# A change to a kernel

A Trainium2 kernel in Tile. Each change is traced through the code before it is run; then its result is given, and at the end why.

## The inputs

From the reference program:

~~~python
kernel_name = 'mk_prb_d1_jaxref_r8_d2275f'
_drawn_inputs = setup_inputs
def setup_inputs(seed: int=0):
    np.random.seed(seed)
    _w = jnp.asarray
    def _L0_attn_setup():
        import jax, jax.numpy as jnp
        import numpy as np
        B, S, E, H = (2, 256, 128, 8)
        DH = E // H
        F = DH // 2
        key = jax.random.key(seed)
        ks = jax.random.split(key, 7)
        sc = E ** (-0.5)
        return {'x': jax.random.normal(ks[0], (B, S, E), dtype=jnp.float32), 'Wq': jax.random.normal(ks[1], (E, E), dtype=jnp.float32) * sc, 'Wk': jax.random.normal(ks[2], (E, E), dtype=jnp.float32) * sc, 'Wv': jax.random.normal(ks[3], (E, E), dtype=jnp.float32) * sc, 'norm_w': jnp.ones((H, DH), dtype=jnp.float32), 'Wo': jax.random.normal(ks[4], (E, E), dtype=jnp.float32) * sc, 'bo': jnp.zeros((E,), dtype=jnp.float32), 'diff_weight': jnp.float32(0.2)}
    _L0_attn_in = _L0_attn_setup()
    def _L0_ffn_setup():
        import jax, jax.numpy as jnp
        import numpy as np
        D_MODEL, FF_DIM = (128, 256)
        N_SHARED, N_ROUTED, TOP_K = (1, 8, 2)
        BATCH, SEQ = (2, 256)
        key = jax.random.key(seed)
        ks = jax.random.split(key, 8)
        init = lambda k, shape: jax.random.normal(k, shape, jnp.float32) * 0.02
        x = jax.random.normal(ks[0], (BATCH, SEQ, D_MODEL), jnp.float32)
        Wg = init(ks[1], (D_MODEL, N_ROUTED))
        Ws1 = init(ks[2], (D_MODEL, FF_DIM))
        Ws3 = init(ks[3], (D_MODEL, FF_DIM))
        Ws2 = init(ks[4], (FF_DIM, D_MODEL))
        We1 = init(ks[5], (N_ROUTED, D_MODEL, FF_DIM))
        We3 = init(ks[6], (N_ROUTED, D_MODEL, FF_DIM))
        We2 = init(ks[7], (N_ROUTED, FF_DIM, D_MODEL))
        return {'x': x, 'Wg': Wg, 'Ws1': Ws1, 'Ws3': Ws3, 'Ws2': Ws2, 'We1': We1, 'We3': We3, 'We2': We2}
    _L0_ffn_in = _L0_ffn_setup()
    _d = {'L0_attn_x': _L0_attn_in['x'], 'L0_attn_Wq': _L0_attn_in['Wq'], 'L0_attn_Wk': _L0_attn_in['Wk'], 'L0_attn_Wv': _L0_attn_in['Wv'], 'L0_attn_norm_w': _L0_attn_in['norm_w'], 'L0_attn_Wo': _L0_attn_in['Wo'], 'L0_attn_bo': _L0_attn_in['bo'], 'L0_attn_diff_weight': _L0_attn_in['diff_weight'], 'L0_ffn_Wg': _L0_ffn_in['Wg'], 'L0_ffn_Ws1': _L0_ffn_in['Ws1'], 'L0_ffn_Ws3': _L0_ffn_in['Ws3'], 'L0_ffn_Ws2': _L0_ffn_in['Ws2'], 'L0_ffn_We1': _L0_ffn_in['We1'], 'L0_ffn_We3': _L0_ffn_in['We3'], 'L0_ffn_We2': _L0_ffn_in['We2']}
    _x0 = _d['L0_attn_x']
    _d['L0_attn_x'] = jax.random.normal(jax.random.fold_in(jax.random.key(seed), 1), (8, 512, 128), dtype=_x0.dtype)
    del _x0
    return _d
def setup_inputs(seed=0):
    import zlib
    import numpy as np
    out = dict(_drawn_inputs(seed))
    spreads = {'L0_attn_norm_w': (1.0, 0.2), 'L0_attn_bo': (0.0, 0.1)}
    factors = {'L0_ffn_Wg': 8.0,
     'L0_ffn_Ws1': 8.0,
     'L0_ffn_Ws3': 8.0,
     'L0_ffn_Ws2': 8.0,
     'L0_ffn_We1': 8.0,
     'L0_ffn_We3': 8.0,
     'L0_ffn_We2': 8.0}
    for name, (base, spread) in spreads.items():
        noise = np.random.default_rng([zlib.crc32(name.encode()), seed]).standard_normal(out[name].shape)
        drawn = base * np.exp(spread * noise) if base else spread * noise
        out[name] = jnp.asarray(drawn.astype(out[name].dtype))
    for name, factor in factors.items():
        out[name] = (out[name] * factor).astype(out[name].dtype)
    return out
~~~

## The kernel

This version passes the check below.

~~~python
from contextlib import ExitStack
import concourse.bass as bass
import concourse.tile as tile
from concourse import mybir
from concourse.ap import dram_disjoint_views
from concourse.masks import make_identity, make_upper_triangular
from concourse._compat import with_exitstack
F32 = mybir.dt.float32
F32R = mybir.dt.float32r
AF = mybir.ActivationFunctionType
ALU = mybir.AluOpType
AX = mybir.AxisListType
PSUM = bass.MemoryType.PSUM
P = 128
H, DH, F = 8, 16, 8
LN_EPS = 1e-05
RMS_EPS = 1.1920928955078125e-07
TOP_K, N_SHARED = 2, 1
HH = 2 * H
STACK = 4 * F
SHIFT = STACK
@with_exitstack
def kernel_body(
    ctx: ExitStack,
    tc: tile.TileContext,
    x: bass.AP,
    Wq: bass.AP,
    Wk: bass.AP,
    Wv: bass.AP,
    norm_w: bass.AP,
    Wo: bass.AP,
    bo: bass.AP,
    diff_weight: bass.AP,
    Wg: bass.AP,
    Ws1: bass.AP,
    Ws3: bass.AP,
    Ws2: bass.AP,
    We1: bass.AP,
    We3: bass.AP,
    We2: bass.AP,
    out: bass.AP,
):
    nc = tc.nc
    B, S, E = x.shape
    NT = S // P
    NE, _, FF = We1.shape
    NF = FF // P
    OUT_SCALE = 0.5 / (N_SHARED + TOP_K)
    TILES = B * NT
    BLOCKS = TOP_K * TILES + NE
    QUAD = 4
    QUADS = BLOCKS // QUAD
    assert BLOCKS % QUAD == 0
    const = ctx.enter_context(tc.tile_pool(name="const", bufs=1))
    p1 = ctx.enter_context(tc.tile_pool(name="p1", bufs=1))
    p2 = ctx.enter_context(tc.tile_pool(name="p2", bufs=2))
    p3 = ctx.enter_context(tc.tile_pool(name="p3", bufs=3))
    p4 = ctx.enter_context(tc.tile_pool(name="p4", bufs=4))
    p8 = ctx.enter_context(tc.tile_pool(name="p8", bufs=8))
    p9 = ctx.enter_context(tc.tile_pool(name="p9", bufs=9))
    ps_1 = ctx.enter_context(tc.tile_pool(name="ps_1", bufs=1, space=PSUM))
    ps_3 = ctx.enter_context(tc.tile_pool(name="ps_3", bufs=3, space=PSUM))
    dram = ctx.enter_context(tc.tile_pool(name="dram", bufs=1, space=bass.MemoryType.DRAM))
    def small_psum(name):
        return ps_3.tile([P, S], F32, tag="mm", name=name)
    def load_x(b, name):
        xt = p9.tile([P, NT, E], F32, tag="x", name=f"{name}_{b}")
        nc.sync.dma_start(out=xt, in_=x[b].rearrange("(p t) e -> p t e", t=NT))
        return xt
    ident = const.tile([P, P], F32, name="ident")
    make_identity(nc, ident)
    minus_half = const.tile([P, NT], F32, name="minus_half")
    nc.gpsimd.memset(minus_half, -0.5)
    zeros = const.tile([P, E], F32, name="zeros")
    nc.gpsimd.memset(zeros, 0.0)
    ones = const.tile([P, TILES * NE], F32, name="ones")
    nc.gpsimd.memset(ones, 1.0)
    xn = {0: load_x(0, "xn")}
    w_raw = const.tile([P, 4, E], F32, name="w_raw")
    for i, w in enumerate((Wq, Wk, Wv, Wo)):
        nc.sync.dma_start(out=w_raw[:, i, :], in_=w)
    wg = const.tile([P, NE], F32, name="wg")
    nc.sync.dma_start(out=wg, in_=Wg)
    LONG = H * S
    plain = {}
    for name, source in (("noughts", zeros), ("units", ones)):
        t = plain[name] = dram.tile([2, LONG], F32, name=name)
        half = P // 2
        nc.scalar.dma_start(
            out=t.rearrange("a (p e) -> (a p) e", e=LONG // half), in_=source[:, : LONG // half]
        )
    for b in range(1, B):
        xn[b] = load_x(b, "xn")
    dw = const.tile([P, 1], F32, name="dw")
    nc.sync.dma_start(out=dw, in_=diff_weight.partition_broadcast(P))
    nw = const.tile([P, 1], F32, name="nw")
    nc.sync.dma_start(out=nw, in_=norm_w.rearrange("h (e o) -> (h e) o", o=1))
    bo_b = const.tile([P, E], F32, name="bo_b")
    nc.sync.dma_start(out=bo_b, in_=bo.partition_broadcast(P))
    s1 = const.tile([P, FF], F32, name="s1")
    nc.sync.dma_start(out=s1, in_=Ws1)
    s3 = const.tile([P, FF], F32, name="s3")
    nc.sync.dma_start(out=s3, in_=Ws3)
    s2 = const.tile([P, NF, E], F32, name="s2")
    nc.sync.dma_start(out=s2, in_=Ws2.rearrange("(c p) d -> p c d", p=P))
    WIDE = 2 * FF + NF * E
    experts = dram.tile([NE * P, WIDE], F32, name="experts")
    slots_in = dram.tile([BLOCKS * P, E], F32, name="slots_in")
    slots_out = dram.tile([BLOCKS * P, E], F32, name="slots_out")
    rev = const.tile([P, NE], F32, name="rev")
    for e in range(NE):
        nc.gpsimd.memset(rev[:, e : e + 1], float(NE - e))
    vals = []
    qst = []
    kst = []
    for i in range(2):
        v = const.tile([P, NT, H, 32], F32, name=f"vals{i}")
        nc.gpsimd.memset(v, 1.0)
        vals.append(v)
        qst.append(const.tile([P, H, S], F32R, name=f"qst{i}"))
        kst.append(const.tile([P, H, S], F32R, name=f"kst{i}"))
    def fill(dst, half, source, queue):
        queue.dma_start(
            out=dst[64 * half + SHIFT : 64 * half + SHIFT + 2]
            .bitcast(F32)
            .rearrange("p u s -> p (u s)"),
            in_=plain[source],
        )
    for dst in kst:
        for half in range(2):
            fill(dst, half, "units", nc.scalar)
    state = {b: {} for b in range(B)}
    gate = const.tile([P, TILES, NE], F32, name="gate")
    def norm(b):
        xt = xn[b]
        stats = p2.tile([P, NT, 6], F32, tag="stats", name=f"stats_{b}")
        both = p2.tile([P, NT, 2], F32, tag="both", name=f"both_{b}")
        for t in range(NT):
            nc.vector.bn_stats(stats[:, t, :], xt[:, t, :])
            nc.vector.bn_aggr(both[:, t, :], stats[:, t, :])
        rstd = p2.tile([P, NT], F32, tag="rstd", name=f"rstd_{b}")
        nc.vector.tensor_scalar(rstd, both[:, :, 1], LN_EPS, None, ALU.add)
        nc.gpsimd.tensor_tensor(rstd, rstd, minus_half, ALU.pow)
        engine = nc.vector if b < B // 2 else nc.gpsimd
        for t in range(NT):
            engine.tensor_scalar(
                xt[:, t, :], xt[:, t, :], both[:, t, 0:1], rstd[:, t : t + 1], ALU.subtract, ALU.mult
            )
    def turn(b):
        px = small_psum(f"px_{b}")
        for t in range(NT):
            nc.tensor.transpose(px[:, t * P : (t + 1) * P], xn[b][:, t, :], ident)
        xnT = p3.tile([P, S], F32, tag="xnT", name=f"xnT_{b}")
        nc.scalar.copy(xnT, px)
        return xnT
    def gates():
        pg = ps_1.tile([P, TILES * NE], F32, tag="av", name="pg")
        for b in range(B):
            xnT = state[b]["xnT"] if b == 0 else turn(b)
            for t in range(NT):
                i = b * NT + t
                nc.tensor.matmul(
                    pg[:, i * NE : (i + 1) * NE],
                    xnT[:, t * P : (t + 1) * P],
                    wg,
                    start=True,
                    stop=True,
                )
        nc.scalar.activation(gate.rearrange("p t e -> p (t e)"), pg, AF.Exp, scale=-1.0)
    share = const.tile([P, TOP_K, TILES], F32, name="share")
    place = const.tile([P, TOP_K, TILES], mybir.dt.uint32, name="place")
    weights_at = const.tile([P, BLOCKS], mybir.dt.uint32, name="weights_at")
    def route():
        wide = [P, TILES, NE]
        def temp(name, shape=wide):
            return const.tile(shape, F32, name=name)
        nc.vector.tensor_scalar(gate, gate, 1.0, None, ALU.add)
        nc.vector.reciprocal(gate, gate)
        rest, at = temp("rest"), temp("at")
        picked = temp("picked", [P, TOP_K, TILES, NE])
        first = temp("first", [P, TILES])
        left = gate
        for k in range(TOP_K):
            top = share[:, k, :]
            nc.vector.tensor_reduce(top, left, AX.X, ALU.max)
            nc.vector.tensor_tensor(at, left, top.unsqueeze(2).to_broadcast(wide), ALU.is_equal)
            nc.vector.tensor_tensor(at, at, rev.unsqueeze(1).to_broadcast(wide), ALU.mult)
            nc.vector.tensor_reduce(first, at, AX.X, ALU.max)
            nc.vector.tensor_tensor(
                picked[:, k], at, first.unsqueeze(2).to_broadcast(wide), ALU.is_equal
            )
            if k == 0:
                nc.vector.scalar_tensor_tensor(rest, picked[:, 0], -2.0, gate, ALU.mult, ALU.add)
                left = rest
        nc.vector.tensor_tensor(at, picked[:, 0], picked[:, 1], ALU.add)
        yield
        flat = at.rearrange("p t e -> p (t e)")
        pc = small_psum("pc")
        n = TILES * NE
        nc.tensor.matmul(pc[:, :n], before, flat, start=True, stop=True)
        nc.tensor.matmul(pc[:, n : 2 * n], ones[:, :P], flat, start=True, stop=True)
        total = temp("total", [P, TILES])
        nc.vector.tensor_tensor(total, share[:, 0, :], share[:, 1, :], ALU.add)
        nc.vector.reciprocal(total, total)
        for k in range(TOP_K):
            nc.vector.scalar_tensor_tensor(
                share[:, k, :], share[:, k, :], OUT_SCALE, total, ALU.mult, ALU.mult
            )
        yield
        counts = temp("counts", [P, NE, TILES])
        nc.vector.tensor_copy(
            counts, pc[:, n : 2 * n].rearrange("p (t e) -> p e t", e=NE)
        )
        ends = p2.tile([P, NE, TILES], F32, tag="h", name="ends")
        nc.vector.tensor_tensor_scan(
            ends.rearrange("p e t -> p (e t)"),
            ones,
            counts.rearrange("p e t -> p (e t)"),
            0.0,
            ALU.mult,
            ALU.add,
        )
        nc.vector.tensor_tensor(counts, ends, counts, ALU.subtract)
        begin = temp("begin", [P, NE])
        nc.vector.tensor_copy(begin, counts[:, :, 0])
        count = temp("count", [P, NE])
        nc.vector.tensor_tensor(count, ends[:, :, TILES - 1], begin, ALU.subtract)
        steps = temp("steps", [P, TILES])
        nc.vector.tensor_scalar(steps, numbers[:, :TILES], float(P), None, ALU.mult)
        full = rest.rearrange("p t e -> p (t e)").rearrange("p (e t) -> p e t", e=NE)
        nc.vector.tensor_tensor(
            full,
            count.unsqueeze(2).to_broadcast([P, NE, TILES]),
            steps.unsqueeze(1).to_broadcast([P, NE, TILES]),
            ALU.is_gt,
        )
        used = temp("used", [P, NE])
        nc.vector.tensor_reduce(used, full, AX.X, ALU.add)
        behind = temp("behind", [P, NE])
        nc.vector.tensor_tensor_scan(behind, ones[:, :NE], used, 0.0, ALU.mult, ALU.add)
        yield
        past = p2.tile([P, BLOCKS, NE - 1], F32, tag="th", name="past")
        nc.vector.tensor_tensor(
            past,
            numbers.unsqueeze(2).to_broadcast([P, BLOCKS, NE - 1]),
            behind[:, : NE - 1].unsqueeze(1).to_broadcast([P, BLOCKS, NE - 1]),
            ALU.is_ge,
        )
        owner = temp("owner", [P, BLOCKS])
        nc.vector.tensor_reduce(owner, past, AX.X, ALU.add)
        nc.vector.tensor_scalar(owner, owner, float(P), row, ALU.mult, ALU.add)
        nc.vector.tensor_copy(weights_at, owner)
        nc.vector.tensor_tensor(behind, behind, used, ALU.subtract)
        nc.vector.scalar_tensor_tensor(behind, behind, float(P), begin, ALU.mult, ALU.subtract)
        nc.vector.tensor_tensor(
            counts, counts, behind.unsqueeze(2).to_broadcast([P, NE, TILES]), ALU.add
        )
        nc.vector.tensor_tensor(
            at,
            counts.rearrange("p e t -> p t e"),
            pc[:, :n].rearrange("p (t e) -> p t e", e=NE),
            ALU.add,
        )
        for k in range(TOP_K):
            nc.vector.tensor_tensor(picked[:, k], picked[:, k], at, ALU.mult)
            nc.vector.tensor_reduce(first, picked[:, k], AX.X, ALU.add)
            nc.vector.tensor_copy(place[:, k, :], first)
        yield
    def scatter():
        views = dram_disjoint_views(slots_in[:, :], TOP_K * TILES)
        for b in range(B):
            for t in range(NT):
                for k in range(TOP_K):
                    i = b * NT + t
                    nc.gpsimd.indirect_dma_start(
                        out=views[k * TILES + i],
                        out_offset=bass.IndirectOffsetOnAxis(ap=place[:, k, i : i + 1], axis=0),
                        in_=xn[b][:, t, :],
                        in_offset=None,
                    )
                yield
    blocks = {}
    def prepare_dram():
        nc.gpsimd.dma_start(
            out=slots_in.rearrange("(p n) e -> p n e", p=P),
            in_=zeros.unsqueeze(1).to_broadcast([P, BLOCKS, E]),
        )
        nc.gpsimd.dma_start(out=experts[:, 0:FF], in_=We1.rearrange("e p f -> (e p) f"))
        nc.gpsimd.dma_start(out=experts[:, FF : 2 * FF], in_=We3.rearrange("e p f -> (e p) f"))
        wide = experts.rearrange("(e p) f -> e p f", p=P)
        for c in range(NF):
            nc.gpsimd.dma_start(
                out=wide[:, :, 2 * FF + c * E : 2 * FF + (c + 1) * E],
                in_=We2[:, c * P : (c + 1) * P, :],
            )
    def fetch(q):
        xq = p2.tile([P, QUAD, E], F32, tag="xq", name=f"xq_{q}")
        nc.sync.dma_start(
            out=xq,
            in_=slots_in[q * QUAD * P : (q + 1) * QUAD * P, :].rearrange("(n p) e -> p n e", p=P),
        )
        ws = []
        for n in range(QUAD):
            w = p8.tile([P, WIDE], F32, tag="w", name=f"w_{q}_{n}")
            j = q * QUAD + n
            nc.gpsimd.indirect_dma_start(
                out=w,
                out_offset=None,
                in_=experts[:, :],
                in_offset=bass.IndirectOffsetOnAxis(ap=weights_at[:, j : j + 1], axis=0),
            )
            ws.append(w)
        blocks[q] = xq, ws
        yield
    def swiglu(ph, pl, tag, name):
        th = p2.tile([P, S], F32, tag="th", name=f"th_{name}")
        nc.scalar.activation(th, ph, AF.Tanh, scale=0.5)
        h = p2.tile([P, S], F32, tag=tag, name=f"h_{name}")
        nc.vector.scalar_tensor_tensor(th, th, 1.0, ph, ALU.add, ALU.mult)
        nc.vector.tensor_tensor(h, th, pl, ALU.mult)
        return h
    def expert(q):
        xq, ws = blocks.pop(q)
        px = small_psum(f"pxq_{q}")
        for n in range(QUAD):
            nc.tensor.transpose(px[:, n * P : (n + 1) * P], xq[:, n, :], ident)
        xT = p2.tile([P, S], F32, tag="xT", name=f"xT_{q}")
        nc.scalar.copy(xT, px)
        yield
        hs = []
        for c in range(NF):
            pair = []
            for i in range(2):
                ph = small_psum(f"ph_{q}_{c}_{i}")
                for n in range(QUAD):
                    ns = slice(n * P, (n + 1) * P)
                    f = i * FF + c * P
                    nc.tensor.matmul(
                        ph[:, ns], ws[n][:, f : f + P], xT[:, ns], start=True, stop=True
                    )
                pair.append(ph)
                if i == 0:
                    yield
            hs.append(swiglu(*pair, "h", f"{q}_{c}"))
            yield
        py = small_psum(f"py_{q}")
        for n in range(QUAD):
            ns = slice(n * P, (n + 1) * P)
            for c in range(NF):
                f = 2 * FF + c * E
                nc.tensor.matmul(
                    py[:, ns], hs[c][:, ns], ws[n][:, f : f + E], start=(c == 0), stop=(c == NF - 1)
                )
        y = p2.tile([P, QUAD, E], F32, tag="y", name=f"y_{q}")
        nc.scalar.copy(y.rearrange("p n e -> p (n e)"), py)
        nc.sync.dma_start(
            out=slots_out[q * QUAD * P : (q + 1) * QUAD * P, :].rearrange("(n p) e -> p n e", p=P),
            in_=y,
        )
        yield
    def settle(b):
        st = state[b]
        st["sums"] = st.get("sums", 0) + 1
        if st["sums"] == 2:
            nc.sync.dma_start(out=out[b].rearrange("(p t) e -> p t e", t=NT), in_=st["r"])
            del state[b]
    def residual(b):
        st = state[b]
        r = st["r"] = load_x(b, "r")
        nc.gpsimd.tensor_tensor(r, r, bo_b.unsqueeze(1).to_broadcast([P, NT, E]), ALU.add)
        yield
    def combine(b):
        r = state[b]["r"]
        for t in range(NT):
            for k in range(TOP_K):
                i = b * NT + t
                y = p8.tile([P, E], F32, tag="yg", name=f"yg_{b}_{t}_{k}")
                nc.gpsimd.indirect_dma_start(
                    out=y,
                    out_offset=None,
                    in_=slots_out[:, :],
                    in_offset=bass.IndirectOffsetOnAxis(ap=place[:, k, i : i + 1], axis=0),
                )
                nc.vector.scalar_tensor_tensor(
                    r[:, t, :], y, share[:, k, i : i + 1], r[:, t, :], ALU.mult, ALU.add
                )
            yield
        settle(b)
    def prepare(b):
        st = state[b]
        xnT = st["xnT"] = turn(b)
        yield
        for i in range(2):
            pq = small_psum(f"pq_{b}_{i}")
            nc.tensor.matmul(
                pq, w_c[:, i].rearrange("p i f u -> p (i f u)"), xnT, start=True, stop=True
            )
            upper = p1.tile([P, S], F32R, tag=f"upper{i}", name=f"upper_{b}_{i}")
            nc.scalar.copy(upper, pq)
            lower = p1.tile([P, S], F32R, tag=f"lower{i}", name=f"lower_{b}_{i}")
            nc.vector.tensor_tensor(lower, pq, upper.bitcast(F32), ALU.subtract)
            st[i] = upper, lower
            yield
    def place_rows(b):
        st = state[b]
        q, k = qst[b % 2], kst[b % 2]
        for half in range(2):
            fill(q, half, "noughts", nc.sync)
        for part, s in ((0, 0), (0, 1), (1, 0), (1, 1)):
            for i, dst, row_of in ((0, q, 2 * part + s), (1, k, part + 2 * s)):
                for half in range(2):
                    queue = nc.scalar if b == 0 and i else nc.sync
                    queue.dma_start(
                        out=dst[64 * half + row_of : 64 * half + STACK : 4].bitcast(F32),
                        in_=st[i][part][64 * half : 64 * half + 64, :].bitcast(F32),
                    )
        pv = small_psum(f"pv_{b}")
        xnT = st["xnT"]
        for t in range(NT):
            nc.tensor.matmul(
                pv[:, t * P : (t + 1) * P],
                xnT[:, t * P : (t + 1) * P],
                w_t[:, 0, :],
                start=True,
                stop=True,
            )
        nc.scalar.copy(
            vals[b % 2].rearrange("p t h e -> p (t h) e")[:, :, 0:DH],
            pv.rearrange("p (n e) -> p n e", e=DH),
        )
        yield
    ROWS = [slice(64 * i, 64 * i + SHIFT + 2) for i in range(2)]
    def maxima(b, w):
        q, k = qst[b % 2], kst[b % 2]
        most = p2.tile([P, NT, 2, 2], F32, tag="most", name=f"most_{b}_{w}")
        for u in range(2):
            for t in range(NT):
                free = (b, w) == (0, 0) or (b, w, u) == (0, 1, 0)
                tag = "sc" if free and t % 2 else "mx"
                sc = ps_1.tile([P, 2, S], F32, tag=tag, name=f"mx_{b}_{w}_{u}_{t}")
                for i in range(2):
                    nc.tensor.matmul(
                        sc[:, i, :],
                        q[ROWS[i], 2 * w + u, t * P : (t + 1) * P],
                        k[ROWS[i], 2 * w + u, :],
                        start=True,
                        stop=True,
                    )
                nc.vector.tensor_reduce(most[:, t, u, :], sc, AX.X, ALU.max, negate=True)
                yield
        parts = p2.tile([P, 2, 2, 2, NT], F32, tag="parts", name=f"parts_{b}_{w}")
        for i in range(2):
            m = most[:, :, :, i].rearrange("p t u -> p u t")
            nc.vector.tensor_copy(parts[:, i, 0].bitcast(F32R), m)
            nc.vector.tensor_tensor(parts[:, i, 1], m, parts[:, i, 0], ALU.subtract)
        n = 2 * 2 * 2 * NT
        state[b]["parts", w] = parts.rearrange("p i l u t -> p (i l u t)"), n
    def shift(b, w):
        q = qst[b % 2]
        parts, n = state[b].pop(("parts", w))
        pm = small_psum(f"pm_{b}_{w}")
        nc.tensor.transpose(pm[:n, :P], parts, ident)
        rows = p2.tile([n, P], F32, tag="rows", name=f"rows_{b}_{w}")
        nc.scalar.copy(rows, pm[:n, :P])
        for i in range(2):
            nc.sync.dma_start(
                out=q[64 * i + SHIFT : 64 * i + SHIFT + 2, 2 * w : 2 * w + 2, :].bitcast(F32),
                in_=rows[n // 2 * i : n // 2 * (i + 1), :],
            )
        yield
    def scores(b, w, c, u):
        sc = ps_1.tile([P, 2, S], F32, tag="sc", name=f"sc_{b}_{w}_{c}_{u}")
        for i in range(2):
            nc.tensor.matmul(
                sc[:, i, :],
                kst[b % 2][ROWS[i], 2 * w + u, c * P : (c + 1) * P],
                qst[b % 2][ROWS[i], 2 * w + u, :],
                start=True,
                stop=True,
            )
        pe = p4.tile([P, 2, S], F32, tag="pe", name=f"pe_{b}_{w}_{c}_{u}")
        nc.scalar.activation(pe, sc, AF.Exp, scale=F**-0.5)
        return pe
    def weigh(b, w, c, pes):
        st = state[b]
        if c == 0:
            st["av"] = ps_1.tile([P, S], F32, tag="av", name=f"av_{b}_{w}")
        for u in range(2):
            for i in range(2):
                g = 2 * u + i
                nc.tensor.matmul(
                    st["av"][32 * g : 32 * g + 32, :],
                    vals[b % 2][:, c, 2 * w + u, :],
                    pes[u][:, i, :],
                    start=(c == 0),
                    stop=(c == NT - 1),
                )
        if c == NT - 1:
            ov = st["ov", w] = p2.tile([P, S], F32, tag="ov", name=f"ov_{b}_{w}")
            nc.scalar.copy(ov, st["av"])
    def shared(b):
        st = state[b]
        st["h"] = []
        for c in range(NF):
            fs = slice(c * P, (c + 1) * P)
            pair = []
            for i, w in enumerate((s1, s3)):
                ph = small_psum(f"ps_{b}_{c}_{i}")
                nc.tensor.matmul(ph, w[:, fs], st["xnT"], start=True, stop=True)
                pair.append(ph)
                if i == 0:
                    yield
            st["h"].append(swiglu(*pair, "hs", f"s_{b}_{c}"))
            yield
    def fold(b, w):
        st = state[b]
        if w == 0:
            st["o"] = p2.tile([P, NT, H, DH], F32, tag="o", name=f"o_{b}")
        ov = st.pop(("ov", w))
        po = small_psum(f"po_{b}_{w}")
        for t in range(NT):
            nc.tensor.transpose(po[:, t * P : (t + 1) * P], ov[:, t * P : (t + 1) * P], ident)
        pn = po.rearrange("p (n r) -> p n r", r=32)
        n = 4 * NT
        rec = p2.tile([P, n], F32, tag="rec", name=f"rec_{b}_{w}")
        nc.vector.reciprocal(rec, pn[:, :, DH])
        odd = rec.rearrange("p (n i) -> p n i", i=2)[:, :, 1]
        nc.vector.tensor_scalar(odd, odd, neg_dw, None, ALU.mult)
        on = p2.tile([P, n, DH], F32, tag="on", name=f"on_{b}_{w}")
        nc.vector.tensor_tensor(
            on, pn[:, :, 0:DH], rec.unsqueeze(2).to_broadcast([P, n, DH]), ALU.mult
        )
        half = on.rearrange("p (t u i) e -> p t u i e", u=2, i=2)
        nc.gpsimd.tensor_tensor(
            st["o"][:, :, 2 * w : 2 * w + 2, :], half[:, :, :, 0], half[:, :, :, 1], ALU.add
        )
        yield
    def conclude(b):
        st = state[b]
        o = st["o"].rearrange("p t h e -> p t (h e)")
        sq = p1.tile([P, NT, E], F32, tag="sq", name=f"sq_{b}")
        nc.gpsimd.tensor_tensor(sq, o, o, ALU.mult)
        rms = p2.tile([P, NT], F32, tag="rms", name=f"rms_{b}")
        nc.vector.tensor_reduce(rms, sq, AX.X, ALU.add)
        nc.vector.tensor_scalar(rms, rms, 1.0 / E, RMS_EPS, ALU.mult, ALU.add)
        nc.gpsimd.tensor_tensor(rms, rms, minus_half, ALU.pow)
        nc.vector.tensor_tensor(o, o, rms.unsqueeze(2).to_broadcast([P, NT, E]), ALU.mult)
        yield
        pn = small_psum(f"pn_{b}")
        for t in range(NT):
            nc.tensor.transpose(pn[:, t * P : (t + 1) * P], o[:, t, :], ident)
        oT = p1.tile([P, S], F32, tag="oT", name=f"oT_{b}")
        nc.scalar.activation(oT, pn, AF.Identity, scale=nw_s)
        yield
        pz = small_psum(f"pz_{b}")
        h0, h1 = st["h"]
        for t in range(NT):
            ts = slice(t * P, (t + 1) * P)
            for i, (left, right) in enumerate(((h0, s2[:, 0, :]), (h1, s2[:, 1, :]), (oT, w_t[:, 1, :]))):
                nc.tensor.matmul(pz[:, ts], left[:, ts], right, start=(i == 0), stop=(i == 2))
        r = st["r"]
        nc.vector.tensor_tensor(r, pz.rearrange("p (t e) -> p t e", e=E), r, ALU.add)
        settle(b)
        yield
    STEPS = 4 * NT
    ROW = 2 * STEPS
    jobs = []
    def job(first, last, steps, part):
        jobs.append([first, last, steps, 0, part])
    AHEAD = 12
    MIX = 46
    EACH = 8
    job(1, 7, 4, route())
    job(7, 39, TILES, scatter())
    for b in range(B):
        at = ROW * b
        if b == 1:
            job(2, 8, 3, prepare(b))
            job(8, 9, 1, place_rows(b))
        elif b > 1:
            job(at - 48, at - 32, 3, prepare(b))
            job(at - 30, at - 29, 1, place_rows(b))
        job(at + 14, at + 18, 4, shared(b))
        job(at + 5, at + 6, 1, residual(b))
        for w in range(4):
            job(at + 8 * w + 10, at + 8 * w + 12, 1, fold(b, w))
            if b or w:
                job(at + 8 * w - 3, at + 8 * w - 2, 1, shift(b, w))
        job(at + 37, at + 44, 3, conclude(b))
    for q in range(QUADS):
        job(MIX + EACH * (q - 1), MIX + EACH * (q - 1) + 1, 1, fetch(q))
        job(MIX + EACH * q, MIX + EACH * (q + 1), 6, expert(q))
    for b in range(B):
        at = MIX + EACH * QUADS + 7 * b
        job(at, at + 7, 4, combine(b))
    def run(part):
        for _ in part:
            pass
    tiles = iter([(b, w, n) for b in range(B) for w in range(4) for n in range(8)])
    streams = {}
    def next_maxima(n):
        for _ in range(n):
            found = next(tiles, None)
            if found is None:
                return
            b, w, k = found
            if k == 0:
                streams[b, w] = maxima(b, w)
            next(streams[b, w])
            if k == 7:
                run(streams.pop((b, w)))
    with tc.manual_schedule(engines={mybir.EngineType.PE, mybir.EngineType.Pool}):
        norm(0)
        first = prepare(0)
        next(first)
        pw = small_psum("pw")
        for i in range(4):
            nc.tensor.transpose(pw[:, i * P : (i + 1) * P], w_raw[:, i, :], ident)
        w_c = const.tile([P, 2, 2, F, H], F32, name="w_c")
        for i in range(2):
            nc.vector.tensor_copy(
                w_c[:, i],
                pw[:, i * P : (i + 1) * P].rearrange("p (u i f) -> p i f u", i=2, f=F),
            )
        w_t = const.tile([P, 2, E], F32, name="w_t")
        nc.scalar.copy(w_t.rearrange("p i e -> p (i e)"), pw[:, 2 * P :])
        run(first)
        run(place_rows(0))
        for b in range(1, B):
            norm(b)
        gates()
        prepare_dram()
        before = const.tile([P, P], F32, name="before")
        make_upper_triangular(nc, before, diag=False)
        number = const.tile([P, BLOCKS], mybir.dt.int32, name="number")
        nc.gpsimd.iota(number, [[1, BLOCKS]], base=0, channel_multiplier=0)
        numbers = const.tile([P, BLOCKS], F32, name="numbers")
        nc.gpsimd.tensor_copy(numbers, number)
        row_i = const.tile([P, 1], mybir.dt.int32, name="row_i")
        nc.gpsimd.iota(row_i, [[1, 1]], base=0, channel_multiplier=1)
        row = const.tile([P, 1], F32, name="row")
        nc.gpsimd.tensor_copy(row, row_i)
        neg_dw = const.tile([P, 1], F32, name="neg_dw")
        nc.vector.tensor_scalar(neg_dw, dw, -1.0, None, ALU.mult)
        keep = const.tile([P, 1], F32, name="keep")
        nc.vector.tensor_scalar(keep, dw, -1.0, 1.0, ALU.mult, ALU.add)
        nw_s = const.tile([P, 1], F32, name="nw_s")
        nc.vector.tensor_scalar(nw_s, nw, keep, None, ALU.mult)
        nc.gpsimd.tensor_scalar(bo_b, bo_b, keep, None, ALU.mult)
        nc.gpsimd.tensor_scalar(s2, s2, OUT_SCALE, None, ALU.mult)
        next_maxima(8)
        run(shift(0, 0))
        next_maxima(AHEAD - 8)
        last = None
        half = 0
        pes = []
        end = ROW * B + 2
        while half < end or jobs:
            step, second_half = divmod(half, 2)
            if step < STEPS * B:
                b, r = divmod(step, STEPS)
                w, c = divmod(r, NT)
                pes.append(scores(b, w, c, second_half))
            next_maxima(1)
            if second_half:
                if last is not None:
                    weigh(*last)
                last = (b, w, c, pes) if pes else None
                pes = []
            for j in sorted(jobs, key=lambda j: j[0]):
                if half < j[0]:
                    continue
                due = j[2] if half >= j[1] - 1 else -(-j[2] * (half + 1 - j[0]) // (j[1] - j[0]))
                while j[3] < due:
                    next(j[4], None)
                    j[3] += 1
                if j[3] == j[2]:
                    run(j[4])
                    jobs.remove(j)
            half += 1
_INS = [
    "L0_attn_x",
    "L0_attn_Wq",
    "L0_attn_Wk",
    "L0_attn_Wv",
    "L0_attn_norm_w",
    "L0_attn_Wo",
    "L0_attn_bo",
    "L0_attn_diff_weight",
    "L0_ffn_Wg",
    "L0_ffn_Ws1",
    "L0_ffn_Ws3",
    "L0_ffn_Ws2",
    "L0_ffn_We1",
    "L0_ffn_We3",
    "L0_ffn_We2",
]
_OUTS = [((8, 512, 128), "float32")]
def kernel(**inputs):
    import numpy as _np
    import concourse.bacc as _bacc
    import concourse.tile as _tile
    from concourse import mybir as _mybir
    from concourse.bass_utils import run_bass_kernel_spmd as _run
    nc = _bacc.Bacc("TRN2", target_bir_lowering=False, num_devices=1)
    arrays, args = {}, []
    for name in _INS:
        a = _np.ascontiguousarray(inputs[name])
        arrays[f"in_{name}_dram"] = a
        args.append(
            nc.dram_tensor(
                f"in_{name}_dram", a.shape, _mybir.dt.from_np(a.dtype), kind="ExternalInput"
            ).ap()
        )
    for i, (shape, dtype) in enumerate(_OUTS):
        dt = _mybir.dt.from_np(_np.dtype(dtype))
        args.append(nc.dram_tensor(f"out_{i}_dram", shape, dt, kind="ExternalOutput").ap())
    with _tile.TileContext(nc) as tc:
        kernel_body(tc, *args)
    r = _run(nc, [arrays], core_ids=[0])
    got = tuple(r.results[0][f"out_{i}_dram"] for i in range(len(_OUTS)))
    return got[0]
~~~

## The check

Each version is built for the chip and then run in the instruction-level simulator with its race detector on. The run must end, and the outputs must be finite and agree with the reference within bounds. A version can fail by a data race, a semaphore race, a deadlock, NaN or inf, wrong values, a read of memory that it has not written, or a refusal by the build. The simulator fills memory that was never written with NaN and refuses most reads of bytes that still belong to an earlier tile. Tile gives a tile its slot at its first write; tiles of one tag take their slots in the order in which the code first writes them, while other ready work may be reordered; a deadlock over slots is found when the kernel is built.

## Change 1, to the kernel above

~~~diff
--- before.py
+++ after.py
@@ -7,6 +7,7 @@
 from concourse._compat import with_exitstack
 F32 = mybir.dt.float32
 F32R = mybir.dt.float32r
+I32 = mybir.dt.int32
 AF = mybir.ActivationFunctionType
 ALU = mybir.AluOpType
 AX = mybir.AxisListType
@@ -105,8 +106,10 @@
     nc.sync.dma_start(out=s2, in_=Ws2.rearrange("(c p) d -> p c d", p=P))
     WIDE = 2 * FF + NF * E
     experts = dram.tile([NE * P, WIDE], F32, name="experts")
-    slots_in = dram.tile([BLOCKS * P, E], F32, name="slots_in")
-    slots_out = dram.tile([BLOCKS * P, E], F32, name="slots_out")
+    T = B * S
+    tokens = dram.tile([T, E], F32, name="tokens")
+    results = dram.tile([TOP_K * T + BLOCKS * P + 1, E], F32, name="results")
+    nc.sync.dma_start(out=results[TOP_K * T + BLOCKS * P :, :], in_=zeros[0:1, :])
     rev = const.tile([P, NE], F32, name="rev")
     for e in range(NE):
         nc.gpsimd.memset(rev[:, e : e + 1], float(NE - e))
@@ -146,6 +149,9 @@
             engine.tensor_scalar(
                 xt[:, t, :], xt[:, t, :], both[:, t, 0:1], rstd[:, t : t + 1], ALU.subtract, ALU.mult
             )
+        nc.sync.dma_start(
+            out=tokens[b * S : (b + 1) * S, :].rearrange("(p t) e -> p t e", t=NT), in_=xt
+        )
     def turn(b):
         px = small_psum(f"px_{b}")
         for t in range(NT):
@@ -168,12 +174,15 @@
                 )
         nc.scalar.activation(gate.rearrange("p t e -> p (t e)"), pg, AF.Exp, scale=-1.0)
     share = const.tile([P, TOP_K, TILES], F32, name="share")
-    place = const.tile([P, TOP_K, TILES], mybir.dt.uint32, name="place")
     weights_at = const.tile([P, BLOCKS], mybir.dt.uint32, name="weights_at")
+    tokens_at = const.tile([P, BLOCKS], mybir.dt.uint32, name="tokens_at")
+    results_at = const.tile([P, BLOCKS], mybir.dt.uint32, name="results_at")
+    slot_share = const.tile([P, BLOCKS], F32, name="slot_share")
     def route():
         wide = [P, TILES, NE]
         def temp(name, shape=wide):
             return const.tile(shape, F32, name=name)
+        place = const.tile([P, TOP_K, TILES], I32, name="place")
         nc.vector.tensor_scalar(gate, gate, 1.0, None, ALU.add)
         nc.vector.reciprocal(gate, gate)
         rest, at = temp("rest"), temp("at")
@@ -242,7 +251,7 @@
         past = p2.tile([P, BLOCKS, NE - 1], F32, tag="th", name="past")
         nc.vector.tensor_tensor(
             past,
-            numbers.unsqueeze(2).to_broadcast([P, BLOCKS, NE - 1]),
+            numbers[:, :BLOCKS].unsqueeze(2).to_broadcast([P, BLOCKS, NE - 1]),
             behind[:, : NE - 1].unsqueeze(1).to_broadcast([P, BLOCKS, NE - 1]),
             ALU.is_ge,
         )
@@ -265,26 +274,91 @@
             nc.vector.tensor_tensor(picked[:, k], picked[:, k], at, ALU.mult)
             nc.vector.tensor_reduce(first, picked[:, k], AX.X, ALU.add)
             nc.vector.tensor_copy(place[:, k, :], first)
-        yield
-    def scatter():
-        views = dram_disjoint_views(slots_in[:, :], TOP_K * TILES)
-        for b in range(B):
-            for t in range(NT):
-                for k in range(TOP_K):
-                    i = b * NT + t
-                    nc.gpsimd.indirect_dma_start(
-                        out=views[k * TILES + i],
-                        out_offset=bass.IndirectOffsetOnAxis(ap=place[:, k, i : i + 1], axis=0),
-                        in_=xn[b][:, t, :],
-                        in_offset=None,
+        part = const.tile([P, TOP_K, TILES], I32, name="part")
+        nc.vector.tensor_scalar(part, place, 7, None, ALU.logical_shift_right)
+        block = temp("block", [P, TOP_K, TILES])
+        nc.vector.tensor_copy(block, part)
+        nc.vector.tensor_scalar(part, place, P - 1, None, ALU.bitwise_and)
+        inner = temp("inner", [P, TOP_K, TILES])
+        nc.vector.tensor_copy(inner, part)
+        yield
+        pi = small_psum("pi")
+        GROUP = 4
+        groups = [(k, g) for k in range(TOP_K) for g in range(0, TILES, GROUP)]
+        size = [P, GROUP, BLOCKS]
+        begun = 0
+        def count_in(here, what):
+            nonlocal begun
+            for t in range(GROUP):
+                nc.tensor.matmul(
+                    pi[:, : 2 * BLOCKS],
+                    here[:, t, :],
+                    what[:, t].rearrange("p i j -> p (i j)"),
+                    start=(begun == 0),
+                    stop=(begun == TOP_K * TILES - 1),
+                )
+                begun += 1
+        aside = []
+        for n, (k, g) in enumerate(groups[:-3]):
+            gs = slice(g, g + GROUP)
+            here = p2.tile([P, GROUP, P], F32, tag="th", name=f"here_{k}_{g}")
+            nc.vector.tensor_tensor(
+                here,
+                numbers[:, :P].unsqueeze(1).to_broadcast([P, GROUP, P]),
+                inner[:, k, gs].unsqueeze(2).to_broadcast([P, GROUP, P]),
+                ALU.is_equal,
+            )
+            what = p2.tile([P, GROUP, 2, BLOCKS], F32, tag="h", name=f"what_{k}_{g}")
+            nc.vector.tensor_tensor(
+                what[:, :, 1],
+                numbers[:, :BLOCKS].unsqueeze(1).to_broadcast(size),
+                block[:, k, gs].unsqueeze(2).to_broadcast(size),
+                ALU.is_equal,
+            )
+            for i, v in enumerate((own, share)):
+                nc.vector.tensor_tensor(
+                    what[:, :, i],
+                    what[:, :, 1],
+                    v[:, k, gs].unsqueeze(2).to_broadcast(size),
+                    ALU.mult,
+                )
+            count_in(here, what)
+            if n % 4 == 3 and aside:
+                count_in(*aside.pop())
+            if n % 4 == 0 and n // 4 < 3:
+                k, g = groups[-1 - n // 4]
+                here = p1.tile([P, GROUP, P], F32, tag="oT", name=f"here_{k}_{g}")
+                what = p1.tile([P, GROUP, 2, BLOCKS], F32, tag="sq", name=f"what_{k}_{g}")
+                for t in range(GROUP):
+                    at_t = slice(g + t, g + t + 1)
+                    nc.gpsimd.tensor_scalar(
+                        here[:, t, :], numbers, inner[:, k, at_t], None, ALU.is_equal
                     )
-                yield
-    blocks = {}
+                    for i, v in enumerate((own, share)):
+                        nc.gpsimd.tensor_scalar(
+                            what[:, t, i],
+                            numbers[:, :BLOCKS],
+                            block[:, k, at_t],
+                            v[:, k, at_t],
+                            ALU.is_equal,
+                            ALU.mult,
+                        )
+                aside.append((here, what))
+            yield
+        nc.vector.tensor_copy(slot_share, pi[:, BLOCKS : 2 * BLOCKS])
+        mine = temp("mine", [P, BLOCKS])
+        nc.vector.tensor_copy(mine, pi[:, :BLOCKS])
+        other = temp("other", [P, BLOCKS])
+        nc.vector.tensor_scalar(other, mine, float(T), float(-T), ALU.is_gt, ALU.mult)
+        nc.vector.scalar_tensor_tensor(other, mine, -1.0, other, ALU.add, ALU.add)
+        nc.vector.tensor_scalar(tokens_at, other, 0.0, None, ALU.max)
+        nc.vector.tensor_scalar(other, mine, 0.5, None, ALU.is_lt)
+        nc.vector.tensor_tensor(other, other, spare, ALU.mult)
+        nc.vector.scalar_tensor_tensor(results_at, mine, -1.0, other, ALU.add, ALU.add)
+        yield
+    blocks, done = {}, {}
+    results_of = []
     def prepare_dram():
-        nc.gpsimd.dma_start(
-            out=slots_in.rearrange("(p n) e -> p n e", p=P),
-            in_=zeros.unsqueeze(1).to_broadcast([P, BLOCKS, E]),
-        )
         nc.gpsimd.dma_start(out=experts[:, 0:FF], in_=We1.rearrange("e p f -> (e p) f"))
         nc.gpsimd.dma_start(out=experts[:, FF : 2 * FF], in_=We3.rearrange("e p f -> (e p) f"))
         wide = experts.rearrange("(e p) f -> e p f", p=P)
@@ -295,14 +369,17 @@
             )
     def fetch(q):
         xq = p2.tile([P, QUAD, E], F32, tag="xq", name=f"xq_{q}")
-        nc.sync.dma_start(
-            out=xq,
-            in_=slots_in[q * QUAD * P : (q + 1) * QUAD * P, :].rearrange("(n p) e -> p n e", p=P),
-        )
         ws = []
+        blocks[q] = xq, ws
         for n in range(QUAD):
             w = p8.tile([P, WIDE], F32, tag="w", name=f"w_{q}_{n}")
             j = q * QUAD + n
+            nc.gpsimd.indirect_dma_start(
+                out=xq[:, n, :],
+                out_offset=None,
+                in_=tokens[:, :],
+                in_offset=bass.IndirectOffsetOnAxis(ap=tokens_at[:, j : j + 1], axis=0),
+            )
             nc.gpsimd.indirect_dma_start(
                 out=w,
                 out_offset=None,
@@ -310,8 +387,7 @@
                 in_offset=bass.IndirectOffsetOnAxis(ap=weights_at[:, j : j + 1], axis=0),
             )
             ws.append(w)
-        blocks[q] = xq, ws
-        yield
+            yield
     def swiglu(ph, pl, tag, name):
         th = p2.tile([P, S], F32, tag="th", name=f"th_{name}")
         nc.scalar.activation(th, ph, AF.Tanh, scale=0.5)
@@ -352,12 +428,29 @@
                     py[:, ns], hs[c][:, ns], ws[n][:, f : f + E], start=(c == 0), stop=(c == NF - 1)
                 )
         y = p2.tile([P, QUAD, E], F32, tag="y", name=f"y_{q}")
-        nc.scalar.copy(y.rearrange("p n e -> p (n e)"), py)
-        nc.sync.dma_start(
-            out=slots_out[q * QUAD * P : (q + 1) * QUAD * P, :].rearrange("(n p) e -> p n e", p=P),
-            in_=y,
-        )
-        yield
+        for n in range(QUAD):
+            j = q * QUAD + n
+            nc.scalar.activation(
+                y[:, n, :],
+                py[:, n * P : (n + 1) * P],
+                AF.Identity,
+                scale=slot_share[:, j : j + 1],
+            )
+        done[q] = y
+        yield
+    def store(q):
+        y = done.pop(q)
+        if not results_of:
+            results_of.extend(dram_disjoint_views(results[:, :], BLOCKS))
+        for n in range(QUAD):
+            j = q * QUAD + n
+            nc.gpsimd.indirect_dma_start(
+                out=results_of[j],
+                out_offset=bass.IndirectOffsetOnAxis(ap=results_at[:, j : j + 1], axis=0),
+                in_=y[:, n, :],
+                in_offset=None,
+            )
+            yield
     def settle(b):
         st = state[b]
         st["sums"] = st.get("sums", 0) + 1
@@ -371,19 +464,13 @@
         yield
     def combine(b):
         r = state[b]["r"]
-        for t in range(NT):
-            for k in range(TOP_K):
-                i = b * NT + t
-                y = p8.tile([P, E], F32, tag="yg", name=f"yg_{b}_{t}_{k}")
-                nc.gpsimd.indirect_dma_start(
-                    out=y,
-                    out_offset=None,
-                    in_=slots_out[:, :],
-                    in_offset=bass.IndirectOffsetOnAxis(ap=place[:, k, i : i + 1], axis=0),
-                )
-                nc.vector.scalar_tensor_tensor(
-                    r[:, t, :], y, share[:, k, i : i + 1], r[:, t, :], ALU.mult, ALU.add
-                )
+        for k in range(TOP_K):
+            at = k * T + b * S
+            y = p2.tile([P, NT, E], F32, tag="xq" if k else "y", name=f"ym_{b}_{k}")
+            nc.sync.dma_start(
+                out=y, in_=results[at : at + S, :].rearrange("(p t) e -> p t e", t=NT)
+            )
+            nc.gpsimd.tensor_tensor(r, r, y, ALU.add)
             yield
         settle(b)
     def prepare(b):
@@ -568,10 +655,9 @@
     def job(first, last, steps, part):
         jobs.append([first, last, steps, 0, part])
     AHEAD = 12
-    MIX = 46
-    EACH = 8
-    job(1, 7, 4, route())
-    job(7, 39, TILES, scatter())
+    MIX = 24
+    EACH = 12
+    job(1, 17, 5 + 13 + 1, route())
     for b in range(B):
         at = ROW * b
         if b == 1:
@@ -588,11 +674,13 @@
                 job(at + 8 * w - 3, at + 8 * w - 2, 1, shift(b, w))
         job(at + 37, at + 44, 3, conclude(b))
     for q in range(QUADS):
-        job(MIX + EACH * (q - 1), MIX + EACH * (q - 1) + 1, 1, fetch(q))
-        job(MIX + EACH * q, MIX + EACH * (q + 1), 6, expert(q))
+        at = MIX + EACH * q
+        job(max(at - EACH, 18), at - 2, QUAD, fetch(q))
+        job(at, at + EACH, 6, expert(q))
+        job(at + EACH, at + 2 * EACH - 4 if q < QUADS - 1 else at + EACH + 1, QUAD, store(q))
     for b in range(B):
-        at = MIX + EACH * QUADS + 7 * b
-        job(at, at + 7, 4, combine(b))
+        at = MIX + EACH * QUADS + 1 + 2 * b
+        job(at, at + 2, 2, combine(b))
     def run(part):
         for _ in part:
             pass
@@ -632,14 +720,16 @@
         prepare_dram()
         before = const.tile([P, P], F32, name="before")
         make_upper_triangular(nc, before, diag=False)
-        number = const.tile([P, BLOCKS], mybir.dt.int32, name="number")
-        nc.gpsimd.iota(number, [[1, BLOCKS]], base=0, channel_multiplier=0)
-        numbers = const.tile([P, BLOCKS], F32, name="numbers")
-        nc.gpsimd.tensor_copy(numbers, number)
-        row_i = const.tile([P, 1], mybir.dt.int32, name="row_i")
-        nc.gpsimd.iota(row_i, [[1, 1]], base=0, channel_multiplier=1)
-        row = const.tile([P, 1], F32, name="row")
-        nc.gpsimd.tensor_copy(row, row_i)
+        def count_up(name, shape, pattern, base, step):
+            whole = const.tile(shape, I32, name=f"{name}_i")
+            nc.gpsimd.iota(whole, pattern, base=base, channel_multiplier=step)
+            t = const.tile(shape, F32, name=name)
+            nc.gpsimd.tensor_copy(t, whole)
+            return t
+        numbers = count_up("numbers", [P, P], [[1, P]], 0, 0)
+        row = count_up("row", [P, 1], [[1, 1]], 0, 1)
+        own = count_up("own", [P, TOP_K, TILES], [[T, TOP_K], [S, B], [1, NT]], 1, NT)
+        spare = count_up("spare", [P, BLOCKS], [[P, BLOCKS]], TOP_K * T + 1, 1)
         neg_dw = const.tile([P, 1], F32, name="neg_dw")
         nc.vector.tensor_scalar(neg_dw, dw, -1.0, None, ALU.mult)
         keep = const.tile([P, 1], F32, name="keep")
~~~

### Trace

1. Hunks in order.
- `I32` alias.
- DRAM: `slots_in`/`slots_out` become `tokens` [4096,128] and `results` [17409,128]; one row of `results` is zeroed by a sync DMA.
- `norm` stores `xt` to `tokens`.
- `place` moves into `route` as int32; `tokens_at`, `results_at`, `slot_share` [P,72] are new.
- `numbers` becomes [P,128], sliced in `past`.
- `route` inverts the placement by one-hot matmuls into `pi` (tag `mm`), with tiles in tags `th`, `h`, `oT`, `sq`. `scatter` goes.
- `prepare_dram` loses the zero fill. `fetch` gathers tokens. `expert` scales by `slot_share`. `store` scatters. `combine` reads plain rows through tags `y`/`xq`; tag `yg` goes.
- Job times change. `count_up` makes `numbers`, `row`, `own`, `spare`.

2. Constants: B=8, S=512, NT=4, TILES=32, NE=8, BLOCKS=72, QUADS=18, T=4096. Is `own` aligned with the token layout? `[[T, TOP_K], [S, B], [1, NT]], 1, NT` gives 1 + 4096k + 512b + t + 4p. `tokens` is stored as `"(p t) e -> p t e"`, so its row is 512b+4p+t. They agree, offset by 1. The pattern has 64 elements, as does [P,2,32].

3. Are the slot indices right? `place` >> 7 is the block and `place & 127` the row. Shift and mask work on int32 in and out with integer immediates; the Trainium skill calls raw-bit shifts and ANDs exact. Then `here[p, t, inner]` is one-hot over 128 rows and `what` holds block one-hot times `own` and `share`. The matmul contracts over p, so `pi[inner, block]` = own and `pi[inner, 72+block]` = share. Each slot has at most one contributor, and 8192 fits fp32 exactly. In the DVE branch, i=0 reads `what[:, :, 1]` while still one-hot; i=1 multiplies it in place last. Correct.

4. Is the accumulation complete? 16 groups exist; n=0..12 handles 13. At n=0, 4, 8 groups 15, 14, 13 are put aside; at n=3, 7, 11 each is popped. The reassigned `k, g, here, what` come after `count_in(here, what)`, so the current group is unaffected. Total matmuls 16·4=64; `begun` is 0 at the first and 63 at the last (n=12). `start` clears the bank once, and all 64 write the same 144 columns. 576 bytes fit a bank.

5. Unused slots: mine=0. `tokens_at` = max(-1, 0) = 0. `results_at` = -1 + spare = 8192+128j+p, at most 17407. Used: k=0 gives 1..4096, not > 4096, so token 0..4095; k=1 gives 4097..8192, minus 4096. `results_at` = mine-1. All indices are in range and unique across all 72 scatters, and rows 0..8191 are each written exactly once. `combine` reads `results[k*T+b*S ...]`, which is therefore fully written. Unused slots carry share 0 times a finite expert result. No NaN source here.

6. Who writes `share` before use? Step two of `route` scales it by OUT_SCALE/total; `what` reads it later. `own`, `spare`, `numbers` are written before the main loop. Default tags: `count_up` reuses the variables `whole` and `t` in a bufs=1 pool, which would put the tiles of each on one slot if the variable named the tag. But the same pool already holds `vals0` and `vals1` live together through one variable `v` with `name=`, so the name keeps them apart.

7. Yields of `route`: 4 + 13 + 1 = 18, and 19 steps over halves 1..16, so it ends at half 16. `fetch(0)` starts at 18 and reads `tokens_at`, `weights_at` afterwards in code order.

8. Can `pi` starve the 3 `mm` slots? It is held from half 4 to half 16. In that window `prepare(1)`, `place_rows(1)`, `shift` and `fold` take one slot at a time. `shared(0)` at halves 14..17 takes a pair: `pi` + 2 = 3 while nothing else opens between them. At half 16 `route` sorts first and finishes, then `shared` opens one, then `prepare(2)` opens `px`. `pi` frees through the two copies on VectorE. No cycle. Afterwards `expert` holds one `ph` for two halves and `shared` one; the third slot circulates.

9. SBUF tags. `th`: 2048 bytes, `here` equal. `h`: 2304 now. `oT`/`sq` bufs=1: the aside at n=4 waits for the matmul at n=3, which is earlier on PE; `conclude(0)` begins at half 37. Code order serves both.

10. Space in bytes per partition: const about 96352 (qst/kst 65536, vals 8192, route temps 7520, others); p9 18432; p8 24576; p4 16384; p3 6144; p2 37248; p1 12544. Sum 211680, against 208 KiB = 212992. About 1.3 KiB remain; `yg` gave back 4096 against about 4512 added. It fits, narrowly.

11. `fetch`/`expert`/`store` trips. q=0: fetch 18..21, expert 24..35, store 36..43. q=1: fetch 24..33, expert 36..47. q=17: expert 228..239, store all at 240. `done[q]` is set in step 6, at half at+11, before store at at+12. `w`: 4 per quad, 8 slots; `fetch(q+1)` starts when `expert(q-1)` has been issued. `y`: two slots, y_{q+2} follows store(q). Combine begins at 241, after the last store.

12. `x` slots (9): `r` now lives until 241+. At half 32b+5 there are b+1 `r` tiles and xn[b+2..7], that is 6-b: 7 in all. Fits. `residual(7)` at 229 precedes `combine(7)` at 255. `settle` counts two from `combine` and `conclude`, in either order.

13. Ordering in DRAM: `tokens` is written by eight tracked DMAs and gathered via `tokens[:, :]`. `results` is scattered through disjoint views and read through the parent, the same parent-and-view pairing that `slots_in` used, and distinctness is proved in step 5. The zeroed last row 17408 is touched by no scatter. Whether 17409 rows matter to `dram_disjoint_views` with 72 views cannot be seen; its old use indexed every view over the whole tensor, so an equal split is not implied.

14. Operands: Pool `tensor_scalar` with [P,1] fp32 scalars reads and writes SBUF only; `is_equal` on Pool is new and the Trainium skill does not say it is barred. `AF.Identity` with a [P,1] scale from PSUM to SBUF is ScalarE's ordinary form. The `combine` add is SBUF only. VectorE reads one PSUM input in each copy from `pi`.

15. Forecast: no certain fault found. The riskiest new access is the scatter into `results` followed by `combine`'s plain reads; `nc.vector.scalar_tensor_tensor(results_at, mine, -1.0, other, ALU.add, ALU.add)` gives each slot its own row, which keeps the scatters apart from one another. Remaining doubt lies in the narrow space and builder checks on the views and the Pool comparison. A pass is expected.

Verdict before the run: it passes the check (chance of passing: 82 in 100).

### Result

The version passed the check. It also gave the right result on a Trainium2 chip.

## Why change 1 passed

A near version was refused by the build:

~~~text
ValueError: Not enough space for pool "p8" with 24 kb per partition, max_allocated=0 in MemoryType.SB. There was 23.125 kb per partition left
  Pool allocated at kernel.py:60
  line 806, in kernel: kernel_body(tc, *args)
~~~

From that version to this one:

~~~diff
--- before.py
+++ after.py
@@ -109,6 +109,6 @@
     T = B * S
     tokens = dram.tile([T, E], F32, name="tokens")
-    results = dram.tile([TOP_K * T + BLOCKS * P, E], F32, name="results")
-    results_of = dram_disjoint_views(results[:, :], BLOCKS)
+    results = dram.tile([TOP_K * T + BLOCKS * P + 1, E], F32, name="results")
+    nc.sync.dma_start(out=results[TOP_K * T + BLOCKS * P :, :], in_=zeros[0:1, :])
     rev = const.tile([P, NE], F32, name="rev")
     for e in range(NE):
@@ -302,5 +302,5 @@
         for n, (k, g) in enumerate(groups[:-3]):
             gs = slice(g, g + GROUP)
-            here = p2.tile([P, GROUP, P], F32, tag="here", name=f"here_{k}_{g}")
+            here = p2.tile([P, GROUP, P], F32, tag="th", name=f"here_{k}_{g}")
             nc.vector.tensor_tensor(
                 here,
@@ -309,5 +309,5 @@
                 ALU.is_equal,
             )
-            what = p2.tile([P, GROUP, 2, BLOCKS], F32, tag="what", name=f"what_{k}_{g}")
+            what = p2.tile([P, GROUP, 2, BLOCKS], F32, tag="h", name=f"what_{k}_{g}")
             nc.vector.tensor_tensor(
                 what[:, :, 1],
@@ -328,6 +328,6 @@
             if n % 4 == 0 and n // 4 < 3:
                 k, g = groups[-1 - n // 4]
-                here = p1.tile([P, GROUP, P], F32, tag="here1", name=f"here_{k}_{g}")
-                what = p1.tile([P, GROUP, 2, BLOCKS], F32, tag="what1", name=f"what_{k}_{g}")
+                here = p1.tile([P, GROUP, P], F32, tag="oT", name=f"here_{k}_{g}")
+                what = p1.tile([P, GROUP, 2, BLOCKS], F32, tag="sq", name=f"what_{k}_{g}")
                 for t in range(GROUP):
                     at_t = slice(g + t, g + t + 1)
@@ -358,4 +358,5 @@
         yield
     blocks, done = {}, {}
+    results_of = []
     def prepare_dram():
         nc.gpsimd.dma_start(out=experts[:, 0:FF], in_=We1.rearrange("e p f -> (e p) f"))
@@ -440,4 +441,6 @@
     def store(q):
         y = done.pop(q)
+        if not results_of:
+            results_of.extend(dram_disjoint_views(results[:, :], BLOCKS))
         for n in range(QUAD):
             j = q * QUAD + n
@@ -464,5 +467,5 @@
         for k in range(TOP_K):
             at = k * T + b * S
-            y = p4.tile([P, NT, E], F32, tag="ym", name=f"ym_{b}_{k}")
+            y = p2.tile([P, NT, E], F32, tag="xq" if k else "y", name=f"ym_{b}_{k}")
             nc.sync.dma_start(
                 out=y, in_=results[at : at + S, :].rearrange("(p t) e -> p t e", t=NT)
~~~

The tightest place is SBUF. The refusal says pool "p8" needs 24 kb per partition and had 23.125 kb. The shape agrees: `w` is [P, 768] fp32, 3072 bytes, with eight slots.

The near version gave its new tiles tags of their own: "here" 4096 bytes, "what" 4608, "here1" 2048, "what1" 2304 and "ym" 8192, together 21248. This version puts them under `tag="th"`, `tag="h"`, `tag="oT"`, `tag="sq"` and `tag="xq" if k else "y"`. Only `h` (+512) and `sq` (+256) grow, so 20480 bytes come back.

That lifts 23.125 KiB to 43.125. After "p8" (24) and "p9" (9 slots of 2048, 18 KiB), taken as following "p8" as the code opens them, 1.125 KiB remains. The shortfall over both pools was 18.875 KiB, so each of the five savings, the least being 2 KiB against 1.125 KiB to spare, was needed.

The recount rests on one rule, with which the message's figures agree: one tag's slots take the largest tile. Sharing stays safe because the route tiles under these tags are last used at half 14, before `shared(0)` first takes `th` at half 15, `expert(0)` takes `th` and `h` from 24 on and `conclude(0)` takes `sq` and `oT` from 37 on, and the last `store` at 240 precedes `combine` at 241. The moved `results_of` and the added zero row were not isolated by a run.

The trace in hindsight. The forecast was right. Step 10 decided it: its 211680 bytes recount exactly, as do the 4512 added and 4096 returned. Its "About 1.3 KiB remain" is a little high: the message puts it at 1152 bytes, 1.125 KiB, the trace having used 212992 as the limit.

Step 11, "at half at+11": six steps over 12 halves fall due at at+10, since 6·11/12 rounds up to 6; `store` still follows. Step 12, "7 in all": true for b up to 6, but at b=7 there are 8 `r` tiles; nine slots hold them. Step 8, `pi` held "to half 16": the eighteenth step, with both copies out of `pi`, falls due at half 15, since 19·15/16 rounds up to 18, and it is issued before the second `ph` of `shared(0)`; the conclusion stands. Step 9 leaves out that `shared(0)` also takes `th`, at half 15, after the last `here`.

Step 13 rested on the unseen `dram_disjoint_views`, and step 14 left the Pool `is_equal` open. The pass and the chip run settle both for this version, not the purpose of row 17408.

To carry over. When a change adds staging tiles to a kernel whose SBUF is nearly full, sum slots times the largest tile per tag in bytes, and check that, with each tile put under an existing tag, no more tiles of that tag are in use together than it has slots.
